# Per-half completion semaphores for the expert output scatter-add and its index staging

A Trainium2 kernel in raw Bass, reviewed for correctness before it was run.

## The reference

~~~python
import numpy as np
import jax
import jax.numpy as jnp
def _softmax(x, axis=-1):
    return jax.nn.softmax(x, axis=axis)
def _gelu(x):
    return jax.nn.gelu(x, approximate=True)
def _silu(x):
    return jax.nn.silu(x)
def _sigmoid(x):
    return jax.nn.sigmoid(x)
def _layernorm(x, axis=-1, eps=1e-05):
    m = jnp.mean(x, axis=axis, keepdims=True)
    v = jnp.var(x, axis=axis, keepdims=True)
    return (x - m) / jnp.sqrt(v + eps)
def _scatter_add(tgt, idx, src, axis=0):
    return tgt.at[idx].add(src)
def _segment_sum(src, seg, n):
    return jax.ops.segment_sum(src, seg, n)
kernel_name = 'mk_gps_d1_gnn_r8_dbdb60'
def setup_inputs(seed: int=0):
    np.random.seed(seed)
    _w = jnp.asarray
    def _rec_inputs():
        import jax
        import jax.numpy as jnp
        _gk = jax.random.key(seed)
        x = -6.415e-05 + 1 * jax.random.normal(jax.random.fold_in(_gk, 1), (1250, 1024), jnp.float32)
        src = jax.random.randint(jax.random.fold_in(_gk, 2), (20000,), 0, 1250, jnp.int32)
        dst = jnp.minimum((1250 * jax.random.uniform(jax.random.fold_in(_gk, 3), (20000,)) ** 2.0).astype(jnp.int32), 9999)
        _o = jnp.argsort(dst, stable=True)
        src = src[_o]
        dst = dst[_o]
        return (x, src, dst)
    x, src, dst = _rec_inputs()
    def _L0_gnn_setup():
        import jax, jax.numpy as jnp
        import numpy as np
        NEG_SLOPE = 0.1
        EPS = 1e-05
        key = jax.random.key(seed)
        k1, k2, k3, k4, k5 = jax.random.split(key, 5)
        N, E, DIN, DOUT = (1250, 20000, 1024, 1024)
        x = jax.random.normal(k1, (N, DIN), dtype=jnp.float32)
        W = jax.random.normal(k2, (DIN, DOUT), dtype=jnp.float32) * 0.02
        a = jax.random.normal(k3, (1, 2 * DOUT), dtype=jnp.float32) * 0.02
        src = jax.random.randint(k4, (E,), 0, N, dtype=jnp.int64)
        dst = jax.random.randint(k5, (E,), 0, N, dtype=jnp.int64)
        return {'x': x, 'W': W, 'a': a, 'src': src, 'dst': dst}
    _L0_gnn_all = _L0_gnn_setup()
    _L0_gnn_in = {k: v for k, v in _L0_gnn_all.items() if k in ('W', 'a')}
    del _L0_gnn_all
    def _L0_mix_setup():
        import jax, jax.numpy as jnp
        import numpy as np
        B, N, D = (4, 512, 1024)
        key = jax.random.key(seed)
        kx, kql, kqr, kk, kv = jax.random.split(key, 5)
        std = 1.0 / D
        return {'x': jax.random.normal(kx, (B, N, D), dtype=jnp.float32), 'w_query_left': jax.random.normal(kql, (D, D), dtype=jnp.float32) * std, 'w_query_right': jax.random.normal(kqr, (D, D), dtype=jnp.float32) * std, 'w_key': jax.random.normal(kk, (D, D), dtype=jnp.float32) * std, 'w_value': jax.random.normal(kv, (D, D), dtype=jnp.float32) * std}
    _L0_mix_all = _L0_mix_setup()
    _L0_mix_in = {k: v for k, v in _L0_mix_all.items() if k in ('w_query_left', 'w_query_right', 'w_key', 'w_value')}
    del _L0_mix_all
    def _L0_ffn_setup():
        import jax, jax.numpy as jnp
        import numpy as np
        B, S, D, E, K = (4, 256, 1024, 8, 2)
        EPS, W_THRES, TEMP = (0.0001, 0.1, 1.0)
        key = jax.random.key(seed)
        k1, k2, k3, k4, k5 = jax.random.split(key, 5)
        x = jax.random.normal(k1, (B, S, D), dtype=jnp.float32)
        gate_W = jax.random.normal(k2, (D, E), dtype=jnp.float32) * 0.02
        gate_b = jnp.zeros((E,), dtype=jnp.float32)
        expert_W = jax.random.normal(k3, (E, D, D), dtype=jnp.float32) * 0.02
        expert_b = jnp.zeros((E, D), dtype=jnp.float32)
        return {'x': x, 'gate_W': gate_W, 'gate_b': gate_b, 'expert_W': expert_W, 'expert_b': expert_b}
    _L0_ffn_all = _L0_ffn_setup()
    _L0_ffn_in = {k: v for k, v in _L0_ffn_all.items() if k in ('gate_W', 'gate_b', 'expert_W', 'expert_b')}
    del _L0_ffn_all
    return {'x': x, 'src': src, 'dst': dst, 'L0_gnn_W': _L0_gnn_in['W'], 'L0_gnn_a': _L0_gnn_in['a'], 'L0_mix_w_query_left': _L0_mix_in['w_query_left'], 'L0_mix_w_query_right': _L0_mix_in['w_query_right'], 'L0_mix_w_key': _L0_mix_in['w_key'], 'L0_mix_w_value': _L0_mix_in['w_value'], 'L0_ffn_gate_W': _L0_ffn_in['gate_W'], 'L0_ffn_gate_b': _L0_ffn_in['gate_b'], 'L0_ffn_expert_W': _L0_ffn_in['expert_W'], 'L0_ffn_expert_b': _L0_ffn_in['expert_b']}
def reference(x, src, dst, L0_gnn_W, L0_gnn_a, L0_mix_w_query_left, L0_mix_w_query_right, L0_mix_w_key, L0_mix_w_value, L0_ffn_gate_W, L0_ffn_gate_b, L0_ffn_expert_W, L0_ffn_expert_b):
    import jax
    import jax.numpy as jnp
    def _L0_gnn_ref(x, W, a, src, dst):
        import jax, jax.numpy as jnp
        import numpy as np
        NEG_SLOPE = 0.1
        EPS = 1e-05
        N = x.shape[0]
        d = W.shape[1]
        h = x @ W
        a_l, a_r = (a[0, :d], a[0, d:])
        al = h @ a_l
        ar = h @ a_r
        e = jnp.exp(-jax.nn.leaky_relu(al[src] + ar[dst], negative_slope=NEG_SLOPE))
        rowsum = jax.ops.segment_sum(e, src, num_segments=N)
        h_prime = jax.ops.segment_sum(e[:, None] * h[dst], src, num_segments=N)
        h_prime = h_prime / (rowsum[:, None] + EPS)
        return jax.nn.elu(h_prime)
    def _L0_mix_ref(x, w_query_left, w_query_right, w_key, w_value):
        import jax, jax.numpy as jnp
        import numpy as np
        B, N, D = (4, 512, 1024)
        query_left = jnp.einsum('bnd,de->bne', x, w_query_left)
        query_right = jnp.einsum('bnd,de->bne', x, w_query_right)
        key = jnp.einsum('bnd,de->bne', x, w_key)
        value = jnp.einsum('bnd,de->bne', x, w_value)
        query = query_left * query_right
        kv_attn = jnp.einsum('bnd,bne->bde', key, value)
        linear_attn = jnp.einsum('bnd,bde->bne', query, kv_attn)
        return linear_attn
    def _L0_ffn_ref(x, gate_W, gate_b, expert_W, expert_b):
        import jax, jax.numpy as jnp
        import numpy as np
        B, S, D, E, K = (4, 256, 1024, 8, 2)
        EPS, W_THRES, TEMP = (0.0001, 0.1, 1.0)
        scores = jnp.maximum((x @ gate_W + gate_b) / TEMP, EPS)
        p = jax.nn.softmax(scores, axis=-1)
        _, topk_idx = jax.lax.top_k(p, K)
        topk_mask = jax.nn.one_hot(topk_idx, E, dtype=p.dtype).sum(-2) > 0
        w = jnp.maximum(p, W_THRES)
        w_gather = jnp.take_along_axis(w, topk_idx, axis=-1)
        total = jax.lax.stop_gradient(w_gather.sum(-1, keepdims=True))
        w = w / total
        comb = jnp.where(topk_mask, w, jnp.zeros_like(w))
        y = jnp.einsum('bsd,edf->bsef', x, expert_W) + expert_b
        out = jnp.einsum('bsef,bse->bsf', y, comb) / K
        return out
    xn = _layernorm(x, axis=-1)
    x = x + _L0_gnn_ref(xn, L0_gnn_W, L0_gnn_a, src, dst) + _L0_mix_ref(xn[None], L0_mix_w_query_left, L0_mix_w_query_right, L0_mix_w_key, L0_mix_w_value)[0]
    x = x + _L0_ffn_ref(_layernorm(x, axis=-1)[None], L0_ffn_gate_W, L0_ffn_gate_b, L0_ffn_expert_W, L0_ffn_expert_b)[0]
    return x
_drawn_inputs = setup_inputs
def setup_inputs(seed=0):
    import zlib
    import numpy as np
    out = dict(_drawn_inputs(seed))
    spreads = {'L0_ffn_gate_b': (0.0, 0.592), 'L0_ffn_expert_b': (0.0, 0.8)}
    factors = {'L0_mix_w_query_left': 8.0,
     'L0_mix_w_query_right': 8.0,
     'L0_mix_w_key': 8.0,
     'L0_mix_w_value': 8.0,
     'L0_gnn_a': 8.0}
    for name, (base, spread) in spreads.items():
        noise = np.random.default_rng([zlib.crc32(name.encode()), seed]).standard_normal(out[name].shape)
        drawn = base * np.exp(spread * noise) if base else spread * noise
        out[name] = jnp.asarray(drawn.astype(out[name].dtype))
    for name, factor in factors.items():
        out[name] = (out[name] * factor).astype(out[name].dtype)
    return out
~~~

## The kernel before

This version passed the check below.

Parts that the change does not touch are left out, as marked.

~~~python
from contextlib import ExitStack
import concourse.bass as bass
from concourse import mybir
def gps_layer(nc, x, src, dst, gnn_W, gnn_a, w_ql, w_qr, w_key, w_value, gate_W, gate_b, expert_W, expert_b, out):
    f32, f32r = mybir.dt.float32, mybir.dt.float32r
    f16, bf16 = mybir.dt.float16, mybir.dt.bfloat16
    i32, i16, u8 = mybir.dt.int32, mybir.dt.int16, mybir.dt.uint8
    ALU, ACT, AX = mybir.AluOpType, mybir.ActivationFunctionType, mybir.AxisListType
    P = 128
    N, D = x.shape
    E = src.shape[0]
    NE = expert_b.shape[0]
    NT = (N + P - 1) // P
    KB = D // P
    HALF = 512
    NH = D // HALF
    MB = HALF // P
    ROWS = [min(P, N - t * P) for t in range(NT)]
    EP = 125
    EC = E // EP
    assert EP * EC == E
    NB = 7
    GSH = 8
    GS = 1 << GSH
    NGR = (N + GS - 1) // GS
    NBK = NGR * NT
    NC = (E + NBK * (P - 1)) // P
    NC = (NC + 15) // 16 * 16
    TB = 2
    NTK = NC // TB
    NEG_SLOPE, GNN_EPS, LN_EPS, GATE_EPS, W_THRES, TOPK = 0.1, 1e-5, 1e-5, 1e-4, 0.1, 2
    NBLK = (TOPK * N + NE * P) // P
    NSLOT = NBLK + 2
    AT_ONCE = 3
    F32_MAX = 3.4028234e38
    QC = []
# ... lines 37 to 39 left out
    QW = max(w for _, w in QC)
    assert sum(w for _, w in QC) == N and N % 2 == 0
    base = (nc.sbuf_base + 31) // 32 * 32
    RING, BIG, ACC, RAW, QT, SMALL = 0, 16384, 36864, 47104, 49152, 52224
    ctx = ExitStack()
    with ctx:
# ... lines 46 to 58 left out
        def sem(name):
            return ctx.enter_context(nc.semaphore(name))
# ... lines 61 to 67 left out
        UPPER = [sum(KB - i for i in range(m)) * P for m in range(KB)]
        NUP = UPPER[-1] + P
        LOWER = {}
# ... lines 71 to 73 left out
        NLOW = len(LOWER) * P
# ... lines 75 to 84 left out
        A = ACC
# ... lines 86 to 88 left out
        X = A + 6144
        qs = at("qs", X, [P, 3, QW])
        HR = 6
        HOT = X + 1664
# ... lines 93 to 95 left out
        CNT = A + 8960
# ... lines 97 to 106 left out
        TAIL = BIG + 2 * KB * N
# ... lines 108 to 118 left out
        HB = NT // 2
# ... lines 120 to 124 left out
        BS = 64
# ... lines 126 to 136 left out
        ATT_N = NT * P
# ... lines 138 to 157 left out
        EX = BIG + 3 * KB * D
# ... lines 159 to 167 left out
        G = RAW
# ... lines 169 to 206 left out
        YB = G
# ... lines 208 to 215 left out
        slot_e = gate("slot_e", [P, NSLOT])
        row_of = at("row_of", RAW + 2 * NT * NE, [P, NH, NSLOT], i32)
        assert NH * NSLOT <= NT * NE
        ident = small("ident", [P, P])
# ... lines 220 to 231 left out
        SH = small_at[0]
# ... lines 233 to 246 left out
        pad_t = at("pad_t", SH + 88, [P, 2, NE])
        out_seen = at("out_seen", SH + 104, [P, NE])
        al2 = small("al2", [P, NH, NT])
        ar2 = small("ar2", [P, NH, NT])
# ... lines 251 to 256 left out
        tok_now = small("tok_now", [P, 1], i32)
        row_put = small("row_put", [P, NH], i32)
        hexp = small("hexp", [P, 1])
        rank = small("rank", [P, NE])
        ps = ctx.enter_context(nc.psum_tensor("ps", [P, 8, HALF], f32))
        kv_d = nc.dram_tensor("kv_d", (D, D), f32).ap()
        mix_d = nc.dram_tensor("mix_d", (N, D), f32).ap()
        xn2_d = nc.dram_tensor("xn2_d", (N, D), f32).ap()
        h_d = nc.dram_tensor("h_d", (N, D), f32).ap()
        q_d = nc.dram_tensor("q_d", (D, N), f32).ap()
        al_d = nc.dram_tensor("al_d", (NT * P, 1), f32).ap()
        tab_d = nc.dram_tensor("tab_d", (P * NC, 1), i32).ap()
        def half(w, h):
            return w.rearrange("(k p) n -> p k n", p=P)[:, :, h * HALF:(h + 1) * HALF]
        CH = [half(w_value, 0), half(w_key, 0), half(w_key, 1), half(w_value, 1), half(w_key, 0), half(w_key, 1),
              half(gnn_W, 0), half(gnn_W, 1)]
        C_W, C_END = 6, 8
        NQ = 2 * KB
        def q_unit(i):
            return (w_ql, w_qr)[i % 2].rearrange("(k p) n -> p k n", p=P)[:, :, i // 2 * P:(i // 2 + 1) * P]
        UNITS = 4
# ... lines 278 to 281 left out
        G_PIECES = []
# ... lines 283 to 289 left out
        LOW_KEYS = list(LOWER)
        LOW_BANKS = [LOW_KEYS[i:i + 4] for i in range(0, len(LOW_KEYS), 4)]
# ... lines 292 to 315 left out
            return first["MIX"] + NH * t + h
        s_x = [sem(f"s_xt{t}") for t in range(NT)]
        s_raw = [sem(f"s_raw{i}") for i in range(2)]
        s_const, s_edges, s_a, s_gw = (sem(n) for n in ("s_const", "s_edges", "s_a", "s_gw"))
        s_xn, s_xhi, s_xlo = sem("s_xn"), sem("s_xhi"), sem("s_xlo")
        s_whi, s_wlo = sem("s_whi"), sem("s_wlo")
        s_full, s_free_act, s_free_dve = sem("s_full"), sem("s_free_act"), sem("s_free_dve")
        s_hi = sem("s_hi")
        s_kvs = [sem(f"s_kvs{i}") for i in range(4)]
        s_xn2 = sem("s_xn2")
        s_ms = [sem(f"s_ms{i}") for i in range(2)]
        s_hst = [sem(f"s_hst{i}") for i in range(4)]
        s_qs = [sem(f"s_qs{c}") for c in range(3)]
        s_q = [sem(f"s_q{i}") for i in range(3)]
        s_qhi, s_qlo = sem("s_qhi"), sem("s_qlo")
        s_kvu = [sem(f"s_kvu{i}") for i in range(2 * UNITS)]
        s_kvhi, s_kvlo = sem("s_kvhi"), sem("s_kvlo")
        s_al, s_alsum, s_ald = sem("s_al"), sem("s_alsum"), sem("s_ald")
        s_alb = [sem(f"s_alb{i}") for i in range(2)]
        s_hhi, s_hlo = sem("s_hhi"), sem("s_hlo")
        s_hot, s_counted, s_cadd, s_cz = sem("s_hot"), sem("s_counted"), sem("s_cadd"), sem("s_cz")
        s_tz0, s_tz, s_scat, s_tabr = sem("s_tz0"), sem("s_tz"), sem("s_scat"), sem("s_tabr")
        s_edge, s_in = sem("s_edge"), sem("s_in")
        s_off, s_offp, s_offi = sem("s_off"), sem("s_offp"), sem("s_offi")
        s_tri, s_tot, s_totp, s_pos = sem("s_tri"), sem("s_tot"), sem("s_totp"), sem("s_pos")
        s_z, s_e, s_att, s_atthi, s_attlo = sem("s_z"), sem("s_e"), sem("s_att"), sem("s_atthi"), sem("s_attlo")
        s_mx = [sem(f"s_mx{i}") for i in range(2)]
        s_part, s_sum = sem("s_part"), sem("s_sum")
        s_rsum, s_x2, s_xm = sem("s_rsum"), sem("s_x2"), sem("s_xm")
        s_x2s = [sem(f"s_x2s{i}") for i in range(2)]
        s_var, s_sd = sem("s_var"), sem("s_sd")
        s_xn2d = [sem(f"s_xn2d{i}") for i in range(2)]
        s_gate_used, s_gate, s_gexp = sem("s_gate_used"), sem("s_gate"), sem("s_gexp")
        s_tri2, s_gtot, s_gtotp, s_toks, s_tokp, s_route = (sem(n) for n in (
            "s_tri2", "s_gtot", "s_gtotp", "s_toks", "s_tokp", "s_route"))
        s_er = [sem(f"s_er{k}") for k in range(KB)]
        s_wtab, s_wsum, s_wslot = sem("s_wtab"), sem("s_wsum"), sem("s_wslot")
        s_bias = [sem(f"s_bias{i}") for i in range(2)]
        s_ehi, s_elo = sem("s_ehi"), sem("s_elo")
        s_gx, s_tok, s_tr, s_lhi, s_llo, s_mm, s_ye = (sem(n) for n in (
            "s_gx", "s_tok", "s_tr", "s_lhi", "s_llo", "s_mm", "s_ye"))
        s_passed = sem("s_passed")
        s_put, s_sum2, s_sc = sem("s_put"), sem("s_sum2"), sem("s_sc")
        s_gpos, s_non, s_nonp, s_pre, s_padt, s_pad, s_padp, s_rows, s_step = (sem(n) for n in (
            "s_gpos", "s_non", "s_nonp", "s_pre", "s_padt", "s_pad", "s_padp", "s_rows", "s_step"))
        s_chain = sem("s_chain")
        s_pool = sem("s_pool")
        block = ctx.enter_context(nc.Block())
        ring_free = {2: first["T0"] + KB, 3: first["KV0"] + 4, 4: first["KV0"] + KB, 5: first["T1"] + KB,
                     6: first["KV1"] + 4, 7: first["KV1"] + KB}
        GNN_END = gnn_job[NT - 1] + 3
        def tick_slots(j):
            per_job = 2
            return range(min(NTK, per_job * max(0, j - 2)), min(NTK, per_job * max(0, j - 1)))
        SPLITS = {("T", 0): {2: 1, 4: 1, 5: 1, 6: 1}, ("KV", 0): {0: 2, 1: 1, 2: 1, 4: 2, 5: 1, 6: 1},
                  ("T", 1): {1: 1, 2: 1, 3: 1, 4: 1}, ("KV", 1): {0: 2, 1: 1, 2: 1, 4: 2, 5: 1, 6: 1}}
        LOADS = [2, 0, 1, 1, 2, 0, 1, 1]
        def splits(stage, h, m):
            return SPLITS[stage, h].get(m, 0)
        TICK_JOBS = 2 + (NTK + 1) // 2
        assert TICK_JOBS <= 3 * NQ + 2 * NH * 2
        @block.sync
        def _(sp):
            def load_unit(u):
                c, r = divmod(u, UNITS)
                if u >= 2:
                    sp.wait_ge(s_wlo, u - 1)
                sp.dma_start(w_raw[:, u % 2], CH[c][:, 2 * r:2 * r + 2, :]).then_inc(s_raw[u % 2], 16)
            for t in range(NT):
                sp.dma_start(acc[0:ROWS[t], t, :], x[t * P:t * P + ROWS[t], :]).then_inc(s_x[t], 16)
                if t == 0:
                    sp.dma_start(src_i[0:EP, :], src.rearrange("(p c) -> p c", c=EC)).then_inc(s_edges, 16)
                    sp.dma_start(dst_i[0:EP, :], dst.rearrange("(p c) -> p c", c=EC)).then_inc(s_edges, 16)
            sp.wait_ge(s_tz0, 1)
            sp.dma_start(tab_d.rearrange("(p c) o -> p (c o)", c=NC), tab_0[:, :]).then_inc(s_tz, 16)
            def load_x(tiles):
                for t in tiles:
                    sp.dma_start(acc[0:ROWS[t], t, :], x[t * P:t * P + ROWS[t], :]).then_inc(s_x[t], 16)
            u = 0
            while u < 2 * UNITS + 2:
                load_unit(u)
                u += 1
            for h in range(NH):
                for m in range(KB):
                    if h == 1 and m == 0:
# ... lines 401 to 474 left out
            for s in s_ms:
                sp.wait_ge(s, 16 * NT)
            for t in range(NT + 1):
                if t + 2 < NT:
                    sp.wait_ge(s_z, t + 1)
                    sp.dma_start(al_bc[:, t % 2, :], al_d[(t + 2) * P:(t + 3) * P, :].rearrange("p o -> o p").partition_broadcast(P)).then_inc(s_alb[t % 2], 16)
                if t < NT:
                    if t >= 2:
                        sp.wait_ge(s_x2s[t % 2], 16 * (t // 2))
                    sp.dma_start(mix_in[0:ROWS[t], t % 2, :], mix_d[t * P:t * P + ROWS[t], :]).then_inc(s_mx[t % 2], 16)
                    sp.dma_start(x_in[0:ROWS[t], t % 2, :], x[t * P:t * P + ROWS[t], :]).then_inc(s_mx[t % 2], 16)
                if t == 0:
                    sp.dma_start(gw[:, :, :], gate_W.rearrange("(k p) e -> p k e", p=P)).then_inc(s_gw, 16)
                    sp.dma_start(gb[:, :], gate_b.rearrange("(o e) -> o e", o=1).partition_broadcast(P)).then_inc(s_gw, 16)
                if t >= 1:
                    i = t - 1
                    sp.wait_ge(s_xn2, NT + i + 1)
                    sp.dma_start(xn2_d[i * P:i * P + ROWS[i], :], xn2[0:ROWS[i], i % 2, :]).then_inc(s_xn2d[i % 2], 16)
                    sp.dma_start(out[i * P:i * P + ROWS[i], :], x_in[0:ROWS[i], i % 2, :]).then_inc(s_x2s[i % 2], 16)
            def load_expert(e, running=None):
                for k in range(KB):
                    if running is not None and k == AT_ONCE:
                        sp.wait_ge(s_gx, first_block[running] * 16 + 32)
                    if e >= 1:
                        sp.wait_ge(s_elo, KB * (e - 1) + k + 1)
                    sp.dma_start(e_raw[k][:, :], expert_W[e, k * P:(k + 1) * P, :]).then_inc(s_er[k], 16)
            def load_bias(e):
                sp.dma_start(bias[:, e % 2, :], expert_b[e:e + 1, :].partition_broadcast(P)).then_inc(s_bias[e % 2], 16)
            sp.wait_ge(s_x2, NT)
            sp.wait_ge(s_full, GNN_END)
            load_expert(0)
            load_bias(0)
            load_bias(1)
            load_expert(1)
            sp.wait_ge(s_route, 1)
            first_block = [sp.value_load(bounds[0:1, e:e + 1], min_val=0, max_val=NBLK) for e in range(NE + 1)]
            for e in range(NE - 1):
                if e + 2 < NE:
                    load_expert(e + 2, running=e)
                if e >= 1:
                    sp.wait_ge(s_ye, first_block[e] * 2 + 2)
                    load_bias(e + 1)
            sp.wait_ge(s_sc, first_block[NE] * 32 + 16)
            sp.sem_inc(s_passed, 1)
            for i in range(2):
                sp.wait_ge(s_x2s[i], 16 * (NT // 2))
        @block.gpsimd
        def _(pool):
            nc.gpsimd.memset(ident[:, :], 0.0).then_inc(s_pool, 1)
            nc.gpsimd.memset(ones[:, :], 1.0).then_inc(s_const, 1)
            pool.wait_ge(s_pool, 1)
            nc.gpsimd.affine_select(out=ident[:, :], in_=ident[:, :], compare_op=ALU.not_equal, fill=1.0,
                                    base=0, pattern=[[-1, P]], channel_multiplier=1).then_inc(s_const, 1)
            nc.gpsimd.iota(rank[:, :], [[-1, NE]], base=NE, channel_multiplier=0,
                           allow_small_or_imprecise_dtypes=True).then_inc(s_const, 1)
            nc.gpsimd.memset(tab_0[:, :], 0).then_inc(s_tz0, 1)
            nc.gpsimd.memset(hexp[:, :], -0.5).then_inc(s_pool, 1)
            e_ = slice(0, EP)
            pool.wait_ge(s_edge, 1)
            for g in range(NGR):
                for b in range(g * NT, (g + 1) * NT):
                    last = nc.gpsimd.tensor_scalar(in8[e_, b, :], bk_f[e_, :], float(b), None, ALU.is_equal)
                last.then_inc(s_in, 1)
            pool.wait_ge(s_full, NB)
            nc.gpsimd.memset(tri[:, :], 0.0).then_inc(s_pool, 1)
            pool.wait_ge(s_pool, 3)
            nc.gpsimd.affine_select(out=tri[:, :], in_=tri[:, :], compare_op=ALU.is_ge, fill=1.0,
                                    base=0, pattern=[[-1, P]], channel_multiplier=1).then_inc(s_tri, 1)
            nc.gpsimd.iota(chunk_no[:, :], [[P, 2]], base=0, channel_multiplier=1,
                           allow_small_or_imprecise_dtypes=True).then_inc(s_tri, 1)
            pool.wait_ge(s_tz, 16)
            pool.wait_ge(s_pos, 1)
            for j in range(EC):
                nc.gpsimd.indirect_dma_start(out=tab_d, out_offset=bass.IndirectOffsetOnAxis(ap=addr_i[0:EP, j:j + 1], axis=0),
                                             in_=val_i[0:EP, j:j + 1], in_offset=None).then_inc(s_scat, 16)
            nc.gpsimd.iota(iota_g[:, :], [[1, GS]], base=1, channel_multiplier=0,
                           allow_small_or_imprecise_dtypes=True).then_inc(s_cz, 1)
            pool.wait_ge(s_wlo, UNITS * C_END)
            pool.wait_ge(s_alsum, 1)
            nc.gpsimd.memset(cnt[:, :, :, :].rearrange("p g t s -> p (g t s)").bitcast(f32), 0.0).then_inc(s_cz, 1)
            def sum_tiles(t):
                pool.wait_ge(s_att, t + 1)
                if t >= 2:
                    pool.wait_ge(s_full, gnn_job[t - 2] + 3)
                if t == 0:
# ... lines 560 to 562 left out
                z, o, half_t = att[t % 2], att_sum[:, t % 2, :], NT // 2
                nc.gpsimd.tensor_tensor(att_part[:, :, :], z[:, 0:half_t, :], z[:, half_t:NT, :], ALU.add).then_inc(s_part, 1)
                pool.wait_ge(s_part, 3 * t + 1)
                nc.gpsimd.tensor_tensor(att_part[:, 0:2, :], att_part[:, 0:2, :], att_part[:, 2:4, :], ALU.add).then_inc(s_part, 1)
                pool.wait_ge(s_part, 3 * t + 2)
                nc.gpsimd.tensor_tensor(att_part[:, 0, :], att_part[:, 0, :], att_part[:, 1, :], ALU.add).then_inc(s_part, 1)
                pool.wait_ge(s_part, 3 * t + 3)
                nc.gpsimd.tensor_tensor(o, att_part[:, 0, :], att_part[:, 4, :], ALU.add).then_inc(s_sum, 1)
            sum_tiles(0)
            for t in range(NT + 2):
                if t >= 2:
                    pool.wait_ge(s_var, NT + t - 1)
                    nc.gpsimd.tensor_tensor(nt2[:, :], mv[:, 1:2], hexp[:, :], ALU.pow).then_inc(s_sd, 1)
                if t + 1 < NT:
                    sum_tiles(t + 1)
                if 1 <= t <= NT:
                    i = t - 1
                    pool.wait_ge(s_mx[i % 2], 32 * (i // 2 + 1))
                    v = x_in[0:ROWS[i], i % 2, :]
                    nc.gpsimd.tensor_tensor(v, v, mix_in[0:ROWS[i], i % 2, :], ALU.add).then_inc(s_xm, 1)
            pool.wait_ge(s_att, NT)
            nc.gpsimd.memset(tri2[:, :], 0.0).then_inc(s_pool, 1)
            pool.wait_ge(s_pool, 4)
            nc.gpsimd.affine_select(out=tri2[:, :], in_=tri2[:, :], compare_op=ALU.is_ge, fill=1.0,
                                    base=0, pattern=[[-1, P]], channel_multiplier=1).then_inc(s_tri2, 1)
            nc.gpsimd.iota(tok[:, :], [[P, NT]], base=0, channel_multiplier=1,
                           allow_small_or_imprecise_dtypes=True).then_inc(s_tri2, 1)
            nc.gpsimd.iota(io16[:, :], [[1, P]], base=0, channel_multiplier=0,
                           allow_small_or_imprecise_dtypes=True).then_inc(s_tri2, 1)
            for i in range(2):
                pool.wait_ge(s_xn2d[i], 16 * (NT // 2))
                pool.wait_ge(s_x2s[i], 16 * (NT // 2))
            steps = [0]
            def step(i):
                steps[0] += 1
                i.then_inc(s_step, 1)
                pool.wait_ge(s_step, steps[0])
            def over_two(v):
                return v.unsqueeze(1).to_broadcast([P, 2, NE])
            G = nc.gpsimd
            pool.wait_ge(s_gpos, 1)
            step(G.tensor_scalar(last_p[:, :], g_cum[:, :], -1.0, float(P), ALU.add, ALU.mult))
            G.tensor_scalar(last_b[:, :], g_cum[:, :], -1.0, None, ALU.add)
            step(G.tensor_tensor(pad_in[:, :, :], g_pos[:, 0:2, :], over_two(last_p[:, :]), ALU.subtract))
            step(G.tensor_scalar(pad_in[:, :, :], pad_in[:, :, :], 0.0, -1.0, ALU.is_ge, ALU.mult))
            step(G.tensor_tensor(pad_in[:, :, :], pad_in[:, :, :], g_mask[:, 0:2, :], ALU.mult))
            step(G.tensor_scalar(pad_in[:, :, :], pad_in[:, :, :], 1.0, None, ALU.add))
            G.tensor_tensor(pad_n[:, :], pad_in[:, 0, :], pad_in[:, 1, :], ALU.add).then_inc(s_non, 1)
            pool.wait_ge(s_route, 1)
            def gather(i):
                nc.gpsimd.tensor_copy(tok_now[:, :], tok_of[:, bass.ds(i, 1)]).then_inc(s_tok, 1)
                pool.wait_ge(s_tok, i + 1)
                pool.sem_inc(s_passed, 1)
                nc.gpsimd.indirect_dma_start(out=gx[:, :], out_offset=None, in_=xn2_d,
                                             in_offset=bass.IndirectOffsetOnAxis(ap=tok_now[:, :], axis=0)).then_inc(s_gx, 16)
            gather(0)
            pool.wait_ge(s_pre, 1)
            step(G.tensor_tensor(pad_at[:, 0, :], pad_pre[:, :], pad_0[:, :], ALU.add))
            step(G.tensor_tensor(pad_at[:, 0, :], pad_at[:, 0, :], last_p[:, :], ALU.subtract))
            step(G.tensor_tensor(pad_at[:, 1, :], pad_at[:, 0, :], pad_in[:, 0, :], ALU.add))
            step(G.tensor_scalar(pad_ok[:, :, :], pad_at[:, :, :], float(P), None, ALU.is_lt))
            step(G.tensor_tensor(pad_ok[:, :, :], pad_ok[:, :, :], pad_in[:, :, :], ALU.mult))
            G.tensor_tensor(pad_t[:, :, :], pad_ok[:, :, :], tokv[:, 0:2].unsqueeze(2).to_broadcast([P, 2, NE]),
                            ALU.mult).then_inc(s_padt, 1)
            blocks = pool.value_load(bounds[0:1, NE:NE + 1], min_val=NE, max_val=NBLK)
            pool.wait_ge(s_tr, 2)
            gather(1)
            pool.wait_ge(s_rows, NH)
            pool.dma_start(out_seen[:, :], out[0:P, 0:NE]).then_inc(s_sc, 16)
            with pool.Fori(0, blocks) as i:
                pool.wait_ge(s_tr, i * 2 + 4)
                gather(i + 2)
                pool.wait_ge(s_sc, i * 32 + 16)
                pool.sem_inc(s_passed, 1)
                nc.gpsimd.tensor_copy(row_put[:, :].unsqueeze(2), row_of[:, :, bass.ds(i, 1)]).then_inc(s_put, 1)
                pool.wait_ge(s_put, i + 1)
                pool.sem_inc(s_passed, 1)
                for h in range(NH):
                    c = slice(h * HALF, (h + 1) * HALF)
                    pool.wait_ge(s_sum2, i * 2 + (2 + h))
                    pool.sem_inc(s_passed, 1)
                    nc.gpsimd.indirect_dma_start(out=out.rearrange("n (h c) -> (n h) c", h=NH),
                                                 out_offset=bass.IndirectOffsetOnAxis(ap=row_put[:, h:h + 1], axis=0),
                                                 in_=y[:, c], in_offset=None, compute_op=ALU.add).then_inc(s_sc, 16)
            pool.wait_ge(s_gx, blocks * 16 + 32)
            pool.sem_inc(s_passed, 1)
        @block.scalar
        def _(act):
            def split_hi(u):
                c, r = divmod(u, UNITS)
                act.wait_ge(s_raw[u % 2], 16 * (u // 2 + 1))
                if c >= 2 and r == 0 and c in ring_free:
                    act.wait_ge(s_full, ring_free[c])
                nc.scalar.copy(w_hi[c % 2][:, 2 * r:2 * r + 2, :], w_raw[:, u % 2]).then_inc(s_whi, 1)
            def evac(n, dst_ap, rows=P, cols=HALF):
                act.wait_ge(s_full, n + 1)
                i = nc.scalar.copy(dst_ap, ps[0:rows, n % NB, 0:cols])
                if owner[n] == "act":
                    i.then_inc(s_free_act, 1)
                else:
                    i.then_inc(s_hi, 1)
            act.wait_ge(s_const, 3)
            for t in range(NT + 1):
                if t < NT:
                    act.wait_ge(s_var, t + 1)
                    nc.scalar.activation(sdx[0:ROWS[t], t % 2:t % 2 + 1], mvx[0:ROWS[t], t % 2, 1:2], ACT.Sqrt).then_inc(s_sd, 1)
                if t >= 1:
                    act.wait_ge(s_xn, t)
                    nc.scalar.copy(xn_hi[0:ROWS[t - 1], t - 1, :], acc[0:ROWS[t - 1], t - 1, :]).then_inc(s_xhi, 1)
            u = 0
            for _ in range(2):
                split_hi(u)
                u += 1
            for i, (m, lo, w) in enumerate(G_PIECES):
                off = UPPER[m] + lo - m * P
                evac(first["G"] + i, gu_hi[:, off:off + w], cols=w)
                if i == NB - 1:
                    for _ in range(2):
                        split_hi(u)
                        u += 1
            for i, keys in enumerate(LOW_BANKS):
                evac(first["LOW"] + 2 * i, gl_hi[:, LOWER[keys[0]]:LOWER[keys[0]] + len(keys) * P], cols=len(keys) * P)
            for h in range(NH):
                for m in range(KB):
                    if h == 1 and m == 0:
                        act.wait_ge(s_full, first["KV0"] + KB)
# ... lines 689 to 809 left out
            act.wait_ge(s_route, 1)
            first_block = [act.value_load(bounds[0:1, e:e + 1], min_val=0, max_val=NBLK) for e in range(NE + 1)]
            for g in range(2):
                block_hi(0, g)
            for e in range(NE):
                if e + 1 < NE:
                    if e >= 1:
                        act.wait_ge(s_mm, first_block[e] * 3)
                    expert_hi(e + 1)
                with act.Fori(first_block[e], first_block[e + 1]) as i:
                    act.wait_ge(s_mm, i * 3 + 2)
                    block_hi(i + 1, 0)
# ... lines 822 to 824 left out
        def _(dve):
# ... lines 826 to 877 left out
            V = nc.vector
# ... lines 879 to 912 left out
            def bucket_places():
# ... lines 914 to 920 left out
                link(V.scalar_tensor_tensor(place0[:, :].rearrange("p (g t) -> p g t", t=NT),
                                            place0[:, :].rearrange("p (g t) -> p g t", t=NT), -1.0, ends[:, :, 0:NT],
                                            ALU.add, ALU.subtract))
                link(V.tensor_tensor(below[:, :, :], chunk_no[:, :].unsqueeze(2).to_broadcast([P, 2, NBK]),
                                     gb_cum[:, :].unsqueeze(1).to_broadcast([P, 2, NBK]), ALU.is_ge))
                link(V.tensor_reduce(off_f[:, :], below[:, :, :], AX.X, ALU.add))
                V.tensor_scalar(off_f[:, :], off_f[:, :], float(NBK - 1), float(GS), ALU.min, ALU.mult).then_inc(s_off, 1)
            def edge_places(v):
                b = slice(v * HB, (v + 1) * HB)
                o = place_sum if v == 0 else place
                if v == 1:
                    dve.wait_ge(s_tz, 16)
                link(V.tensor_tensor(o[e_, :, :], run8[e_, b, :], place0[e_, b].unsqueeze(2).to_broadcast([EP, HB, EC]), ALU.add))
                link(V.tensor_tensor(o[e_, :, :], o[e_, :, :], in8[e_, b, :], ALU.mult))
                if v >= 1:
# ... lines 936 to 1022 left out
            REGS = 8
# ... lines 1024 to 1035 left out
            def add(b, j):
# ... lines 1037 to 1049 left out
                flat = cnt[:, :, :, :].rearrange("p g t s -> p (g t s)")
                o = flat[:, bass.ds(offset["now"][q % REGS], GS)]
                V.tensor_tensor(o, ps[:, 7, j * GS:(j + 1) * GS], o, ALU.add).then_inc(s_cadd, 1)
            def ticks_start(j):
# ... lines 1054 to 1089 left out
            def scores(t):
# ... lines 1091 to 1094 left out
                if t >= 2:
                    dve.wait_ge(s_atthi, t - 1)
                    dve.wait_ge(s_attlo, t - 1)
                    dve.wait_ge(s_sum, t - 1)
                link(nc.vector.tensor_tensor(z, al_bc[:, t % 2, :].unsqueeze(1).to_broadcast([P, NT, P]),
                                             ar[:, :].unsqueeze(2).to_broadcast([P, NT, P]), ALU.add))
                nc.vector.scalar_tensor_tensor(z, z, NEG_SLOPE, z, ALU.mult, ALU.max).then_inc(s_z, 1)
            def weights(t):
# ... lines 1103 to 1179 left out
            def over_experts(v):
                return v.unsqueeze(2).to_broadcast([P, NT, NE])
            def over_tiles(v):
                return v.unsqueeze(1).to_broadcast([P, NT, NE])
            if ROWS[-1] == P:
                link(V.tensor_copy(sc[:, :, :], gps))
# ... lines 1186 to 1188 left out
            S = sc[:, :, :]
# ... lines 1190 to 1205 left out
            link(V.tensor_tensor(g_in[:, :, :], g_mask[:, :, :].rearrange("p t e -> p e t"),
                                 valid[:, :].unsqueeze(1).to_broadcast([P, NE, NT]), ALU.mult))
            flat2 = g_in[:, :, :].rearrange("p a b -> p (a b)")
            link(V.tensor_tensor_scan(g_run[:, :, :].rearrange("p a b -> p (a b)"), flat2, flat2, 0.0, ALU.add, ALU.max))
# ... lines 1210 to 1238 left out
            for c in range(2):
                C2 = slice(c * NT, (c + 1) * NT)
                V.tensor_tensor(tok_r[:, C2, :], io16[:, :].unsqueeze(1).to_broadcast([P, NT, P]),
                                p_lo[:, c, :].unsqueeze(2).to_broadcast([P, NT, P]), ALU.is_equal)
                link(V.tensor_tensor(tok_s[:, C2, :], io16[:, 0:NSLOT].unsqueeze(1).to_broadcast([P, NT, NSLOT]),
                                     p_hi[:, c, :].unsqueeze(2).to_broadcast([P, NT, NSLOT]), ALU.is_equal))
                V.tensor_tensor(tok_c[:, C2, :], tok_s[:, C2, :], tokv[:, :].unsqueeze(2).to_broadcast([P, NT, NSLOT]),
                                ALU.mult).then_inc(s_toks, 1)
            dve.wait_ge(s_tokp, 1)
            link(V.tensor_scalar(slot_f[:, :], ps[:, 7, 0:NSLOT], -1.0, None, ALU.add))
            V.tensor_scalar(tok_of[:, :], slot_f[:, :], 0.0, None, ALU.max).then_inc(s_route, 1)
            dve.sem_inc(s_ye, 2)
            dve.sem_inc(s_sum2, 1)
            def expert_lo(e, rows=range(KB)):
                for k in rows:
# ... lines 1254 to 1273 left out
            link(last)
            link(V.tensor_copy(w_part[:, 0, :], w12[:, :]))
            link(V.tensor_tensor(w_rest[:, :], w12[:, :], w_part[:, 0, :], ALU.subtract))
            link(V.tensor_copy(w_part[:, 1, :], w_rest[:, :]))
            link(V.tensor_tensor(w_rest[:, :], w_rest[:, :], w_part[:, 1, :], ALU.subtract))
            link(V.tensor_copy(w_part[:, 2, :], w_rest[:, :]))
            for j in range(3):
                last = V.tensor_tensor(tok_w[:, :, j, :], tok_s[:, :, :],
                                       w_part[:, j, :].unsqueeze(2).to_broadcast([P, 2 * NT, NSLOT]), ALU.mult)
            last.then_inc(s_wtab, 1)
            dve.wait_ge(s_padt, 1)
            V.tensor_tensor(last_c[:, :, :], io16[:, 0:NSLOT].unsqueeze(1).to_broadcast([P, NE, NSLOT]),
                            last_b[:, :].unsqueeze(2).to_broadcast([P, NE, NSLOT]), ALU.is_equal)
            link(V.tensor_tensor(pad_r[:, :, :, :].rearrange("p t e s -> p (t e) s"), io16[:, :].unsqueeze(1).to_broadcast([P, 2 * NE, P]),
                                 pad_at[:, :, :].rearrange("p t e -> p (t e)").unsqueeze(2).to_broadcast([P, 2 * NE, P]), ALU.is_equal))
            for c in range(2):
                last = V.tensor_tensor(pad_c[:, c, :, :], last_c[:, :, :], pad_t[:, c, :].unsqueeze(2).to_broadcast([P, NE, NSLOT]), ALU.mult)
            last.then_inc(s_pad, 1)
            expert_lo(0, range(0, 1))
            block_lo(0, 0)
            expert_lo(0, range(1, MB + 1))
            block_lo(0, 1)
            expert_lo(0, range(MB + 1, KB))
            dve.wait_ge(s_padp, 1)
            link(V.tensor_tensor(slot_f[:, :], ps[:, 6, 64:64 + NSLOT], slot_f[:, :], ALU.add))
            for h in range(NH):
                V.tensor_scalar(row_of[:, h, :], slot_f[:, :], float(NH), float(h), ALU.mult, ALU.add).then_inc(s_rows, 1)
            dve.wait_ge(s_wsum, 1)
            V.tensor_reduce(w_slot[:, :], ps[:, 7, 0:3 * NSLOT].rearrange("p (j s) -> p s j", j=3), AX.X, ALU.add).then_inc(s_wslot, 1)
            first_block = [dve.value_load(bounds[0:1, e:e + 1], min_val=0, max_val=NBLK) for e in range(NE + 1)]
            for e in range(NE):
                if e + 1 < NE:
                    expert_lo(e + 1)
                dve.wait_ge(s_bias[e % 2], 16 * (e // 2 + 1))
                with dve.Fori(first_block[e], first_block[e + 1]) as i:
                    dve.wait_ge(s_sum2, i * 2 + 1)
                    for h in range(NH):
                        c = slice(h * HALF, (h + 1) * HALF)
                        dve.wait_ge(s_mm, i * 3 + (1 + 2 * h))
                        V.tensor_tensor(yb[:, c], ps[:, h, :], bias[:, e % 2, c], ALU.add).then_inc(s_ye, 1)
                        if h == 0:
                            block_lo(i + 1, 0)
                            dve.wait_ge(s_sc, i * 32 + 16)
                        dve.wait_ge(s_ye, i * 2 + (3 + h))
                        V.tensor_scalar(y[:, c], yb[:, c], w_slot[:, bass.ds(i, 1)], None, ALU.mult).then_inc(s_sum2, 1)
                        if h == 1:
                            block_lo(i + 1, 1)
        @block.tensor
        def _(pe):
            def bank_free(n):
                if n >= NB:
                    pe.wait_ge(*released(n - NB))
            def chunk_ready(c):
                pe.wait_ge(s_wlo, UNITS * (c + 1))
            def three(o, lh, ll, rh, rl, k, last_k):
                nc.tensor.matmul(o, lh, rh, start=(k == 0), stop=False)
                nc.tensor.matmul(o, lh, rl, start=False, stop=False)
                return nc.tensor.matmul(o, ll, rh, start=False, stop=(k == last_k))
            def gram_piece(i, t):
                m, lo, w = G_PIECES[i]
                r = ROWS[t]
                a, b = (v[0:r, t, m * P:(m + 1) * P] for v in (xn_hi, xn_lo))
                c, d = (v[0:r, t, lo:lo + w] for v in (xn_hi, xn_lo))
                last = three(ps[:, i % NB, 0:w], a, b, c, d, t, NT - 1)
                if t == NT - 1:
                    last.then_inc(s_full, 1)
            for t in range(NT):
                pe.wait_ge(s_xlo, t + 1)
                for i in range(NB):
                    gram_piece(i, t)
            for i in range(NB, len(G_PIECES)):
                bank_free(i)
                for t in range(NT):
                    gram_piece(i, t)
            def bucket_totals():
                pe.wait_ge(s_tot, 1)
                nc.tensor.matmul(ps[:, 7, 0:NBK], tri[0:EP, :], tot[0:EP, :], start=True, stop=True)
                nc.tensor.matmul(ps[:, 7, NBK:2 * NBK], ones[0:EP, :], tot[0:EP, :], start=True, stop=True).then_inc(s_totp, 1)
            pe.wait_ge(s_const, 3)
            for i, keys in enumerate(LOW_BANKS):
                for part, (g, n) in enumerate(((gu_hi, first["LOW"] + 2 * i), (gu_lo, first["LOW"] + 2 * i + 1))):
                    bank_free(n)
                    if i == 0:
                        pe.wait_ge(s_free_dve, released(first["G"] + len(G_PIECES) - 1)[1])
                    if i == len(LOW_BANKS) - 1 and part == 0:
# ... lines 1359 to 1515 left out
            pe.wait_ge(s_route, 1)
            first_block = [pe.value_load(bounds[0:1, e:e + 1], min_val=0, max_val=NBLK) for e in range(NE + 1)]
            pe.wait_ge(s_gx, 16)
            for g in range(2):
# ... lines 1520 to 1531 left out
            for e in range(NE):
                with pe.Fori(first_block[e], first_block[e + 1]) as i:
                    for h in range(NH):
                        c = slice(h * HALF, (h + 1) * HALF)
# ... lines 1536 to 1550 left out
_INS = ["x", "src", "dst", "L0_gnn_W", "L0_gnn_a", "L0_mix_w_query_left", "L0_mix_w_query_right", "L0_mix_w_key",
        "L0_mix_w_value", "L0_ffn_gate_W", "L0_ffn_gate_b", "L0_ffn_expert_W", "L0_ffn_expert_b"]
def kernel(**inputs):
# ... lines 1554 to 1558 left out
    for name in _INS:
        a = np.ascontiguousarray(inputs[name])
        arrays["in_" + name] = a
        args.append(nc.dram_tensor("in_" + name, a.shape, mybir.dt.from_np(a.dtype), kind="ExternalInput").ap())
    y = nc.dram_tensor("out_0", inputs["x"].shape, mybir.dt.float32, kind="ExternalOutput").ap()
# ... lines 1564 to 1567 left out
~~~

## The change

The two column halves of each routed block's output go to DRAM as separate accumulating scatters. The change gives each half its own completion semaphore, `s_sc[0]` and `s_sc[1]`, in place of one shared count. Pool and DVE then wait in their loops only for the previous scatter of the half they are about to reuse, and SP waits at the end on both. Row indices are staged one column at a time, so half 0 of a block can start while half 1 of the block before is still in flight.

~~~diff
--- before.py
+++ after.py
@@ -354,9 +354,9 @@
         s_ehi, s_elo = sem("s_ehi"), sem("s_elo")
         s_gx, s_tok, s_tr, s_lhi, s_llo, s_mm, s_ye = (sem(n) for n in (
             "s_gx", "s_tok", "s_tr", "s_lhi", "s_llo", "s_mm", "s_ye"))
         s_passed = sem("s_passed")
-        s_put, s_sum2, s_sc = sem("s_put"), sem("s_sum2"), sem("s_sc")
+        s_put, s_sum2, s_sc = sem("s_put"), sem("s_sum2"), [sem(f"s_sc{h}") for h in range(2)]
         s_gpos, s_non, s_nonp, s_pre, s_padt, s_pad, s_padp, s_rows, s_step = (sem(n) for n in (
             "s_gpos", "s_non", "s_nonp", "s_pre", "s_padt", "s_pad", "s_padp", "s_rows", "s_step"))
         s_chain = sem("s_chain")
         s_pool = sem("s_pool")
@@ -513,9 +513,10 @@
                     load_expert(e + 2, running=e)
                 if e >= 1:
                     sp.wait_ge(s_ye, first_block[e] * 2 + 2)
                     load_bias(e + 1)
-            sp.wait_ge(s_sc, first_block[NE] * 32 + 16)
+            for h in range(NH):
+                sp.wait_ge(s_sc[h], first_block[NE] * 16 + 16)
             sp.sem_inc(s_passed, 1)
             for i in range(2):
                 sp.wait_ge(s_x2s[i], 16 * (NT // 2))
         @block.gpsimd
@@ -627,24 +628,27 @@
             blocks = pool.value_load(bounds[0:1, NE:NE + 1], min_val=NE, max_val=NBLK)
             pool.wait_ge(s_tr, 2)
             gather(1)
             pool.wait_ge(s_rows, NH)
-            pool.dma_start(out_seen[:, :], out[0:P, 0:NE]).then_inc(s_sc, 16)
+            for h in range(NH):
+                pool.dma_start(out_seen[:, NE // NH * h:NE // NH * (h + 1)], out[0:P, NE // NH * h:NE // NH * (h + 1)]).then_inc(s_sc[h], 16)
+            for h in range(NH):
+                pool.wait_ge(s_sc[h], 16)
             with pool.Fori(0, blocks) as i:
                 pool.wait_ge(s_tr, i * 2 + 4)
                 gather(i + 2)
-                pool.wait_ge(s_sc, i * 32 + 16)
-                pool.sem_inc(s_passed, 1)
-                nc.gpsimd.tensor_copy(row_put[:, :].unsqueeze(2), row_of[:, :, bass.ds(i, 1)]).then_inc(s_put, 1)
-                pool.wait_ge(s_put, i + 1)
-                pool.sem_inc(s_passed, 1)
                 for h in range(NH):
                     c = slice(h * HALF, (h + 1) * HALF)
+                    pool.wait_ge(s_sc[h], i * 16 + 16)
+                    pool.sem_inc(s_passed, 1)
+                    nc.gpsimd.tensor_copy(row_put[:, h:h + 1], row_of[:, h, bass.ds(i, 1)]).then_inc(s_put, 1)
                     pool.wait_ge(s_sum2, i * 2 + (2 + h))
+                    pool.sem_inc(s_passed, 1)
+                    pool.wait_ge(s_put, i * 2 + (1 + h))
                     pool.sem_inc(s_passed, 1)
                     nc.gpsimd.indirect_dma_start(out=out.rearrange("n (h c) -> (n h) c", h=NH),
                                                  out_offset=bass.IndirectOffsetOnAxis(ap=row_put[:, h:h + 1], axis=0),
-                                                 in_=y[:, c], in_offset=None, compute_op=ALU.add).then_inc(s_sc, 16)
+                                                 in_=y[:, c], in_offset=None, compute_op=ALU.add).then_inc(s_sc[h], 16)
             pool.wait_ge(s_gx, blocks * 16 + 32)
             pool.sem_inc(s_passed, 1)
         @block.scalar
         def _(act):
@@ -1312,9 +1316,9 @@
                         dve.wait_ge(s_mm, i * 3 + (1 + 2 * h))
                         V.tensor_tensor(yb[:, c], ps[:, h, :], bias[:, e % 2, c], ALU.add).then_inc(s_ye, 1)
                         if h == 0:
                             block_lo(i + 1, 0)
-                            dve.wait_ge(s_sc, i * 32 + 16)
+                        dve.wait_ge(s_sc[h], i * 16 + 16)
                         dve.wait_ge(s_ye, i * 2 + (3 + h))
                         V.tensor_scalar(y[:, c], yb[:, c], w_slot[:, bass.ds(i, 1)], None, ALU.mult).then_inc(s_sum2, 1)
                         if h == 1:
                             block_lo(i + 1, 1)
~~~

## The check

The check is the build for the chip, then a run in the instruction-level simulator with its race detector on. The run must end, and the outputs must be finite and agree with the reference within bounds. The ways it can end:

A. it passes
B. a data race: two accesses to the same memory (SBUF, PSUM or DRAM) that nothing orders, a PSUM bank conflict among them
C. a semaphore race: a wait that different increments can meet, or an increment or clear that is not ordered with a wait and can change what the wait sees
D. deadlock or hang: instructions wait on each other for ever, whether the build finds the cycle, the simulator stops, or the run times out
E. NaN or inf turns up in an output or on the way
F. wrong values: finite, but they differ from the reference by more than the check allows
G. a read of memory that was never written or still holds another tile's data, or an access out of bounds
H. the build refuses the kernel: no space, an operand or instruction that the hardware rules do not allow, or a check of the builder such as low-precision accumulation
I. the chip stops the program with an error

## The review, before the run

**`s_sc[h]` counts.** The preload `out_seen` DMA gives each semaphore 16, and each trip adds one scatter of 16. Before trip i's scatter of half h the count is 16 + 16i, which is what `pool.wait_ge(s_sc[h], i * 16 + 16)` and the DVE's `dve.wait_ge(s_sc[h], i * 16 + 16)` ask for. SP's final wait, `first_block[NE] * 16 + 16`, equals 16 + 16·blocks on each half.

Pool waits for the old count before it issues the next scatter on that semaphore. At most one DMA per semaphore is therefore in flight, and no partial count from a later DMA can satisfy an earlier wait. The DMA page of the Trainium skill warns of exactly that mixing; the old shared count had two in flight, but waited only for their joint total.

**Could a count run past DVE's wait?** Scatter (i, h) needs `s_sum2 >= 2i+2+h`, which DVE raises only after its own `s_sc[h]` wait. With the initial `dve.sem_inc(s_sum2, 1)`, the multiply for (i, h) makes the count 2i+2+h, so the number is exact.

**`y` halves.** DVE writes `y[:, c]` for half h after scatter (i−1, h) has completed. While scatter (i−1, 1) still reads columns 512–1023, DVE may write columns 0–511; these are disjoint. The old code already overlapped scatter (i, 0) with the write of the other half.

**`row_put`.** Column h is rewritten after the `s_sc[h]` wait, so the scatter that last read that column is done. The other scatter may still be reading the other column, which is different bytes. `s_put` now rises twice a trip: (i, 0) makes 2i+1 and (i, 1) makes 2i+2, matching `pool.wait_ge(s_put, i * 2 + (1 + h))`. The scatter therefore reads an index column whose copy has completed.

**`out` in DRAM.** The new overlap is scatter (i, 1) with scatter (i+1, 0). In the `(n h) c` view they touch rows 2n+1 and 2n, from `row_of = slot*NH + h`, so no byte is shared even for one token. The passing version already had (i, 0) and (i, 1) in flight together, so the detector accepts such halves. Same-half scatters of successive blocks stay ordered by `s_sc[h]`, so no read-modify-write is lost and the order of additions per element is unchanged.

**The preload.** Both `out_seen` reads take columns 0–7 of `out`, all inside half 0. The read signalled on `s_sc[1]` therefore conflicts with the first half-0 scatter, which in the loop waits only on `s_sc[0]`. The added `for h in range(NH): pool.wait_ge(s_sc[h], 16)` before the loop closes this. This place deserves the least trust: without those two waits it would be a real race. The two pieces are [0:4] and [4:8] of the same tile, inside its former range.

**Deadlock.** Pool's trip is: `s_tr`, gather, then per half `s_sc[h]`, copy, `s_sum2`, `s_put`, scatter. The new `s_sc` waits are weaker than the old one. `s_put` is raised by Pool's own preceding copy, and DVE's half-1 multiply needs only the previous trip's half-1 scatter. No new cycle appears.

**End of run.** SP waits on both halves, so the final writes are covered.

**Build.** `row_of[:, h, bass.ds(i, 1)]` and `row_put[:, h:h+1]` are both [P, 1] int32. One more semaphore makes about 143 declared, under the 256 on the core, of which some are reserved. A few more register expressions appear on Pool and DVE; consecutive register waits already existed on DVE. No visible use of `s_sc` is left as a scalar, though omitted lines cannot be inspected.

**Numerics and uninitialised reads.** Values are unchanged. `row_of` is ready through `s_rows`, and `w_slot` and `bias` are untouched.

Remaining risk: the detector may track the index tile more coarsely than by column, or an omitted line may still use `s_sc`.

A 0.89, B 0.04, C 0.02, D 0.02, E 0.002, F 0.008, G 0.003, H 0.015, I 0.002

Forecast: A

## The result

The version passed the check. It also gave the right result on a Trainium2 chip.

## An earlier try

An earlier version of this change failed with a data race:

~~~text
RaceCondition: Single-core race (core 0)
WRITE(out_0) without proper synchronization with prior op READ(out_0) that updates s_sc1 to 16, but this WRITE only waited on s_sc1 >= 0. Both are SDMA packets (numbered per (queue, engine) ring, over the whole run, in the order their producers registered them): prior is packets on SWDGE queue 0 (qPoolDynamic) engines 0,1,2,3,4,5,6,7,8,9,10,11,12,13,14,15 (#163 on engine 0); current is packet #165 on SWDGE queue 0 (qPoolDynamic) engine 2: one is a single packet on engine 2 and the other is sprayed over several engines, of which that one is not known to move, alone, the bytes both touch, so no  [cut]
Prior Instruction I-1693 :  PL DMACopy out=[dt.float32@out_seen_212_set+4:[[8, 128], [1, 4]]] in=[dt.float32@out_0_set+4:[[1024, 128], [1, 4]]] queue=qPoolDynamic mode=Copy oob_is_err=True cce_op=AluOpType.bypass single_packet=False ant_dge_precooked=False  update:S[s_sc1]+=16
[cut]
~~~

From that version to this one:

~~~diff
--- before.py
+++ after.py
@@ -625,18 +625,20 @@
             step(G.tensor_tensor(pad_ok[:, :, :], pad_ok[:, :, :], pad_in[:, :, :], ALU.mult))
             G.tensor_tensor(pad_t[:, :, :], pad_ok[:, :, :], tokv[:, 0:2].unsqueeze(2).to_broadcast([P, 2, NE]),
                             ALU.mult).then_inc(s_padt, 1)
             blocks = pool.value_load(bounds[0:1, NE:NE + 1], min_val=NE, max_val=NBLK)
             pool.wait_ge(s_tr, 2)
             gather(1)
             pool.wait_ge(s_rows, NH)
             for h in range(NH):
                 pool.dma_start(out_seen[:, NE // NH * h:NE // NH * (h + 1)], out[0:P, NE // NH * h:NE // NH * (h + 1)]).then_inc(s_sc[h], 16)
+            for h in range(NH):
+                pool.wait_ge(s_sc[h], 16)
             with pool.Fori(0, blocks) as i:
                 pool.wait_ge(s_tr, i * 2 + 4)
                 gather(i + 2)
                 for h in range(NH):
                     c = slice(h * HALF, (h + 1) * HALF)
                     pool.wait_ge(s_sc[h], i * 16 + 16)
                     pool.sem_inc(s_passed, 1)
                     nc.gpsimd.tensor_copy(row_put[:, h:h + 1], row_of[:, h, bass.ds(i, 1)]).then_inc(s_put, 1)
                     pool.wait_ge(s_sum2, i * 2 + (2 + h))
~~~

## Why

The earlier try decides the riskiest place, which is the preload. Both reads take their bytes from `out[0:P, NE // NH * h:NE // NH * (h + 1)]`. With eight experts these are columns 0–3 and 4–7, all inside column half 0. The second read signals `s_sc[1]`, although its bytes belong to the half whose scatters wait on `s_sc[0]`.

In the loop, the first half-0 scatter comes after `pool.wait_ge(s_sc[h], i * 16 + 16)` with h = 0, so only the first read was covered. The tool reported a `WRITE(out_0)` against a `READ(out_0) that updates s_sc1 to 16`, and said the write `only waited on s_sc1 >= 0`. The prior instruction is the DMA with `in=[dt.float32@out_0_set+4:[[1024, 128], [1, 4]]]`, the read of columns 4–7.

The writer's own line is cut. It follows as the half-0 scatter, because a half-1 scatter would have waited for 16 on `s_sc1` and writes columns 512–1023. Both DMAs were on one queue, and that did not order them.

The only difference to the passing version is a loop over `pool.wait_ge(s_sc[h], 16)` before the `Fori`, so those waits repair the race. The wait on `s_sc[0]` repeats what trip 0 asks for. By the code, the wait on `s_sc[1]` is the one that matters; neither wait was left out alone (not run). In the version before the change, one read and one count sufficed, since `pool.wait_ge(s_sc, i * 32 + 16)` preceded both scatters.

**`y`.** DVE rewrites half h in trip i after `dve.wait_ge(s_sc[h], i * 16 + 16)`. That is the preload plus i scatters of the same half. The wait now stands outside `if h == 0`. Kept inside it on `s_sc[0]` alone, half 1 could be overwritten while scatter (i−1, 1) still read it (not run).

**`row_put`.** The column is copied only after the previous scatter of that half has completed. The scatter that uses it waits for `pool.wait_ge(s_put, i * 2 + (1 + h))`. Two copies a trip give 2i+1 and 2i+2. With the old `i + 1` kept, trip 0's second scatter could go ahead on the first copy's increment and read column 1 too early (not run).

**`out`.** Scatters of the same half are one behind the other through `s_sc[h]`, so accumulations into one row do not overlap between blocks. The new overlap, (i, 1) with (i+1, 0), touches odd and even rows of the `(n h) c` view, because `row_of` is `NH` times the slot value plus `h`.

**End.** SP waits for `first_block[NE] * 16 + 16` on both semaphores.

The evidence does not show whether the change saves time. It does not exercise other routings than those the check's inputs give.

## On a chip

The chip run gave the right result, but one right result does not prove that an ordering holds in every timing. The DMA page of the Trainium skill says that nothing holds the bytes between an accumulating DMA's read and its write, so safety between one scatter and another rests on the `s_sc[h]` waits and on the disjoint half rows in the code. No repeated chip runs are shown.

## The review in hindsight

The forecast was right, and the deciding step was the preload paragraph. It noticed that both `out_seen` reads lie in columns 0–7, "all inside half 0", while the second one signals `s_sc[1]`. It then traced the first half-0 scatter to a wait on `s_sc[0]` only, and closed the gap with the added waits before the loop. It said that without them there would be a real race, and the earlier try's report is that race, down to the semaphore and the columns.

The remaining doubts it listed are settled by the pass: the race detector accepted the index tile split by column, and no omitted line uses `s_sc` in a way that breaks the build. The counts for `s_put`, `s_sum2` and the final SP waits were worked out with numbers and agree with the code. One small omission is that it did not say that the preload wait on `s_sc[0]` is already implied by the loop's first trip; this does not affect the conclusion.

## What to carry to other kernels

When one completion semaphore is split into several, list every operation that fed the old count, the one-off setup DMA included, and check which bytes each one touches. An operation may signal one new semaphore while its bytes belong to the owner of another, and then a wait that used to cover it no longer does. Being on the same DMA queue does not by itself replace that wait. Recompute each wait value for the new number of increments per trip, on every engine that reads the count.
